# Four-stage conditioned residual chain (RNN, batch softmax weighting, dense tanh, GRU) as a chunked raw-Bass pipeline with hand-placed semaphores

A Trainium2 kernel in raw Bass, reviewed for correctness before it was run.

## The reference

~~~python
import numpy as np
import jax
import jax.numpy as jnp
def _softmax(x, axis=-1):
    return jax.nn.softmax(x, axis=axis)
def _gelu(x):
    return jax.nn.gelu(x, approximate=True)
def _silu(x):
    return jax.nn.silu(x)
def _sigmoid(x):
    return jax.nn.sigmoid(x)
def _layernorm(x, axis=-1, eps=1e-05):
    m = jnp.mean(x, axis=axis, keepdims=True)
    v = jnp.var(x, axis=axis, keepdims=True)
    return (x - m) / jnp.sqrt(v + eps)
def _scatter_add(tgt, idx, src, axis=0):
    return tgt.at[idx].add(src)
def _segment_sum(src, seg, n):
    return jax.ops.segment_sum(src, seg, n)
kernel_name = 'mk_cond_resid_d4_seqx_r2_62f061'
def setup_inputs(seed: int=0):
    np.random.seed(seed)
    _w = jnp.asarray
    def _rec_inputs():
        import jax
        import jax.numpy as jnp
        _rk = jax.random.key(seed)
        x = -0.000125 + 0.9999 * jax.random.normal(jax.random.fold_in(_rk, 1), (2, 2048, 512), jnp.float32)
        _lenS = 2048 - jax.random.randint(jax.random.fold_in(_rk, 7), (2,), 0, max(1, 2048 // 4) + 1, jnp.int32)
        _lenS2 = 2048 - jax.random.randint(jax.random.fold_in(_rk, 8), (2,), 0, max(1, 2048 // 4) + 1, jnp.int32)
        cond_1024 = -0.00493535 + 1.00056 * jax.random.normal(jax.random.fold_in(_rk, 11), (2, 512), jnp.float32)
        return (x, cond_1024)
    x, cond_1024 = _rec_inputs()
    def _L0_cond_setup():
        import jax, jax.numpy as jnp
        import numpy as np
        N, T, D, H = (64, 256, 512, 512)
        key = jax.random.key(seed)
        k1, k2, k3, k4 = jax.random.split(key, 4)
        x = jax.random.normal(k1, (N, T, D), dtype=jnp.float32)
        h0 = jax.random.normal(k2, (N, H), dtype=jnp.float32)
        Wx = jax.random.normal(k3, (D, H), dtype=jnp.float32) / np.sqrt(D)
        Wh = jax.random.normal(k4, (H, H), dtype=jnp.float32) / np.sqrt(H)
        b = jnp.zeros((H,), dtype=jnp.float32)
        return {'x': x, 'h0': h0, 'Wx': Wx, 'Wh': Wh, 'b': b}
    _L0_cond_all = _L0_cond_setup()
    _L0_cond_in = {k: v for k, v in _L0_cond_all.items() if k in ('Wx', 'Wh', 'b')}
    del _L0_cond_all
    def _L1_cond_setup():
        import jax, jax.numpy as jnp
        import numpy as np
        key = jax.random.key(seed)
        k1, k2 = jax.random.split(key)
        B, S, D = (32, 1024, 512)
        query = jax.random.normal(k1, (B, D), dtype=jnp.float32)
        values = jax.random.normal(k2, (B, S, D), dtype=jnp.float32)
        return {'query': query, 'values': values}
    _L1_cond_all = _L1_cond_setup()
    _L1_cond_in = {k: v for k, v in _L1_cond_all.items() if k in ()}
    del _L1_cond_all
    def _L2_cond_setup():
        import jax, jax.numpy as jnp
        import numpy as np
        B, S, I, H = (16, 1024, 512, 512)
        key = jax.random.key(seed)
        ks = jax.random.split(key, 6)
        scale_ih = 1.0 / np.sqrt(I)
        scale_hh = 1.0 / np.sqrt(H)
        return {'x': jax.random.normal(ks[0], (B, S, I), dtype=jnp.float32), 'hx': jax.random.normal(ks[1], (B, H), dtype=jnp.float32), 'W_ih': jax.random.normal(ks[2], (H, I), dtype=jnp.float32) * scale_ih, 'W_hh': jax.random.normal(ks[3], (H, H), dtype=jnp.float32) * scale_hh, 'b_ih': jax.random.normal(ks[4], (H,), dtype=jnp.float32) * scale_ih, 'b_hh': jax.random.normal(ks[5], (H,), dtype=jnp.float32) * scale_hh}
    _L2_cond_all = _L2_cond_setup()
    _L2_cond_in = {k: v for k, v in _L2_cond_all.items() if k in ('W_ih', 'W_hh', 'b_ih', 'b_hh')}
    del _L2_cond_all
    def _L3_cond_setup():
        import jax, jax.numpy as jnp
        import numpy as np
        INPUT_DIM = 512
        HIDDEN_DIM = 512
        CHUNK_SIZE = 4
        def _linear_params(key, fan_in, fan_out):
            kw, kb = jax.random.split(key)
            bound = 1.0 / np.sqrt(fan_in)
            W = jax.random.uniform(kw, (fan_in, fan_out), jnp.float32, -bound, bound)
            b = jax.random.uniform(kb, (fan_out,), jnp.float32, -bound, bound)
            return (W, b)
        def _gru_forward(x, h0, Wz, bz, Wr, br, Wh, bh, Wp, bp):
            B, T, D = x.shape
            t = jnp.arange(T)
            do_prop = ((t + 1) % CHUNK_SIZE == 0) & (t < T - 1)
            xs = jnp.transpose(x, (1, 0, 2))
            def step(h, inp):
                x_t, prop = inp
                comb = jnp.concatenate([x_t, h], axis=-1)
                z = jax.nn.sigmoid(comb @ Wz + bz)
                r = jax.nn.sigmoid(comb @ Wr + br)
                comb2 = jnp.concatenate([x_t, r * h], axis=-1)
                h_cand = jnp.tanh(comb2 @ Wh + bh)
                h_new = (1.0 - z) * h + z * h_cand
                h_next = jnp.where(prop, jnp.tanh(h_new @ Wp + bp), h_new)
                return (h_next, h_new)
            _, ys = jax.lax.scan(step, h0, (xs, do_prop))
            return jnp.transpose(ys, (1, 0, 2))
        key = jax.random.key(seed)
        ks = jax.random.split(key, 6)
        x = jax.random.normal(ks[0], (64, 256, INPUT_DIM), jnp.float32)
        h0 = jax.random.normal(ks[1], (64, HIDDEN_DIM), jnp.float32)
        Wz, bz = _linear_params(ks[2], INPUT_DIM + HIDDEN_DIM, HIDDEN_DIM)
        Wr, br = _linear_params(ks[3], INPUT_DIM + HIDDEN_DIM, HIDDEN_DIM)
        Wh, bh = _linear_params(ks[4], INPUT_DIM + HIDDEN_DIM, HIDDEN_DIM)
        Wp, bp = _linear_params(ks[5], HIDDEN_DIM, HIDDEN_DIM)
        return {'x': x, 'h0': h0, 'Wz': Wz, 'bz': bz, 'Wr': Wr, 'br': br, 'Wh': Wh, 'bh': bh, 'Wp': Wp, 'bp': bp}
    _L3_cond_all = _L3_cond_setup()
    _L3_cond_in = {k: v for k, v in _L3_cond_all.items() if k in ('Wz', 'bz', 'Wr', 'br', 'Wh', 'bh', 'Wp', 'bp')}
    del _L3_cond_all
    return {'x': x, 'cond_1024': cond_1024, 'L0_cond_Wx': _L0_cond_in['Wx'], 'L0_cond_Wh': _L0_cond_in['Wh'], 'L0_cond_b': _L0_cond_in['b'], 'L2_cond_W_ih': _L2_cond_in['W_ih'], 'L2_cond_W_hh': _L2_cond_in['W_hh'], 'L2_cond_b_ih': _L2_cond_in['b_ih'], 'L2_cond_b_hh': _L2_cond_in['b_hh'], 'L3_cond_Wz': _L3_cond_in['Wz'], 'L3_cond_bz': _L3_cond_in['bz'], 'L3_cond_Wr': _L3_cond_in['Wr'], 'L3_cond_br': _L3_cond_in['br'], 'L3_cond_Wh': _L3_cond_in['Wh'], 'L3_cond_bh': _L3_cond_in['bh'], 'L3_cond_Wp': _L3_cond_in['Wp'], 'L3_cond_bp': _L3_cond_in['bp']}
def reference(x, cond_1024, L0_cond_Wx, L0_cond_Wh, L0_cond_b, L2_cond_W_ih, L2_cond_W_hh, L2_cond_b_ih, L2_cond_b_hh, L3_cond_Wz, L3_cond_bz, L3_cond_Wr, L3_cond_br, L3_cond_Wh, L3_cond_bh, L3_cond_Wp, L3_cond_bp):
    import jax
    import jax.numpy as jnp
    def _L0_cond_ref(x, h0, Wx, Wh, b):
        import jax, jax.numpy as jnp
        import numpy as np
        N, T, D, H = (64, 256, 512, 512)
        xw = jnp.einsum('ntd,dh->nth', x, Wx) + b
        def step(prev_h, xw_t):
            next_h = jnp.tanh(prev_h @ Wh + xw_t)
            return (next_h, next_h)
        _, hs = jax.lax.scan(step, h0, jnp.swapaxes(xw, 0, 1))
        return jnp.swapaxes(hs, 0, 1)
    def _L1_cond_ref(query, values):
        import jax, jax.numpy as jnp
        import numpy as np
        D = query.shape[-1]
        weights = jnp.einsum('bd,bsd->bs', query, values) / jnp.sqrt(jnp.asarray(D, query.dtype))
        weights = jax.nn.softmax(weights, axis=0)
        return values * weights[..., None]
    def _L2_cond_ref(x, hx, W_ih, W_hh, b_ih, b_hh):
        import jax, jax.numpy as jnp
        import numpy as np
        B, S, I, H = (16, 1024, 512, 512)
        h_term = hx @ W_hh.T + b_hh + b_ih
        x_term = jnp.einsum('bsi,hi->bsh', x, W_ih)
        out = jnp.tanh(x_term + h_term[:, None, :])
        return out
    def _L3_cond_ref(x, h0, Wz, bz, Wr, br, Wh, bh, Wp, bp):
        import jax, jax.numpy as jnp
        import numpy as np
        INPUT_DIM = 512
        HIDDEN_DIM = 512
        CHUNK_SIZE = 4
        def _linear_params(key, fan_in, fan_out):
            kw, kb = jax.random.split(key)
            bound = 1.0 / np.sqrt(fan_in)
            W = jax.random.uniform(kw, (fan_in, fan_out), jnp.float32, -bound, bound)
            b = jax.random.uniform(kb, (fan_out,), jnp.float32, -bound, bound)
            return (W, b)
        def _gru_forward(x, h0, Wz, bz, Wr, br, Wh, bh, Wp, bp):
            B, T, D = x.shape
            t = jnp.arange(T)
            do_prop = ((t + 1) % CHUNK_SIZE == 0) & (t < T - 1)
            xs = jnp.transpose(x, (1, 0, 2))
            def step(h, inp):
                x_t, prop = inp
                comb = jnp.concatenate([x_t, h], axis=-1)
                z = jax.nn.sigmoid(comb @ Wz + bz)
                r = jax.nn.sigmoid(comb @ Wr + br)
                comb2 = jnp.concatenate([x_t, r * h], axis=-1)
                h_cand = jnp.tanh(comb2 @ Wh + bh)
                h_new = (1.0 - z) * h + z * h_cand
                h_next = jnp.where(prop, jnp.tanh(h_new @ Wp + bp), h_new)
                return (h_next, h_new)
            _, ys = jax.lax.scan(step, h0, (xs, do_prop))
            return jnp.transpose(ys, (1, 0, 2))
        return _gru_forward(x, h0, Wz, bz, Wr, br, Wh, bh, Wp, bp)
    x = x + _L0_cond_ref(x, cond_1024, L0_cond_Wx, L0_cond_Wh, L0_cond_b)
    x = x + _L1_cond_ref(cond_1024, x)
    x = x + _L2_cond_ref(x, cond_1024, L2_cond_W_ih, L2_cond_W_hh, L2_cond_b_ih, L2_cond_b_hh)
    x = x + _L3_cond_ref(x, cond_1024, L3_cond_Wz, L3_cond_bz, L3_cond_Wr, L3_cond_br, L3_cond_Wh, L3_cond_bh, L3_cond_Wp, L3_cond_bp)
    return x
_drawn_inputs = setup_inputs
def setup_inputs(seed=0):
    import zlib
    import numpy as np
    out = dict(_drawn_inputs(seed))
    spreads = {'L0_cond_b': (0.0, 0.1)}
    factors = {'L2_cond_b_ih': 5.846,
     'L2_cond_b_hh': 5.589,
     'L3_cond_bz': 45.051,
     'L3_cond_Wr': 36.7,
     'L3_cond_br': 64.0,
     'L3_cond_bh': 8.0,
     'L3_cond_bp': 8.0}
    for name, (base, spread) in spreads.items():
        noise = np.random.default_rng([zlib.crc32(name.encode()), seed]).standard_normal(out[name].shape)
        drawn = base * np.exp(spread * noise) if base else spread * noise
        out[name] = jnp.asarray(drawn.astype(out[name].dtype))
    for name, factor in factors.items():
        out[name] = (out[name] * factor).astype(out[name].dtype)
    return out
~~~

## The kernel

A first version; none has passed the check yet.

The kernel runs the four residual layers in one pass over 128 chunks of 16 time steps. In each iteration the RNN works on chunk i, the softmax and dense layers on chunk i-1, and the GRU on chunk i-2, so that the two recurrences overlap. Features are laid out so that four column-tiled matmuls into the four quadrants of a PSUM bank, followed by one 32x32-block Vector transpose, return every product in the layout of its input. The GRU blend is a two-element scan per feature, and sigmoids are written as scaled tanh so that ScalarE needs only tanh and exp.

~~~python
import concourse.bass as bass
from concourse import mybir
from contextlib import ExitStack
B, T, D = 2, 2048, 512
P = 128
QUAD = 32
NJ = P // QUAD
KT = D // P
STEPS = QUAD // B
ROWS = STEPS * B
CHUNKS = T // STEPS
PROP = 4
LAG = 2
GROUPS = STEPS // PROP
def cond_resid_kernel(nc, xT, condT, w_rnn_x, w_rnn_h, b_rnn, w_ih, w_hh, b_ih, b_hh,
                      w_rc_x, w_z_x, w_r_h, w_z_h, w_c_h, b_r, b_c, b_z, w_p, b_p, out):
    fp32 = mybir.dt.float32
    ALU = mybir.AluOpType
    ACT = mybir.ActivationFunctionType
    ctx = ExitStack()
    with ctx:
        def sb(name, *free):
            return ctx.enter_context(nc.sbuf_tensor(name, [P, *free], fp32))[:]
        def sem(name):
            return ctx.enter_context(nc.semaphore(name))
        rnn_x = sb("rnn_x", KT, D)
        rnn_h = sb("rnn_h", KT, D)
        ih = sb("ih", KT, D)
        hh = sb("hh", KT, D)
        rc_x = sb("rc_x", KT, NJ, 2 * P)
        z_x = sb("z_x", KT, D)
        r_h = sb("r_h", KT, D)
        z_h = sb("z_h", KT, D)
        c_h = sb("c_h", KT, D)
        prop_w = sb("prop_w", KT, D)
        bias_rnn = sb("bias_rnn", KT)
        bias_ih = sb("bias_ih", KT)
        bias_hh = sb("bias_hh", KT)
        bias_rcz = sb("bias_rcz", 3 * KT)
        bias_p = sb("bias_p", KT)
        cond = sb("cond", KT, B)
        ones = sb("ones", QUAD)
        x_next = sb("x_next", KT, ROWS)
        x_mid = sb("x_mid", KT, ROWS)
        rnn_hist = sb("rnn_hist", KT, ROWS)
        rnn_in_new = sb("rnn_in_new", KT, ROWS)
        rnn_in = sb("rnn_in", KT, ROWS)
        gates_new = sb("gates_new", 3 * KT, ROWS)
        gates_in = sb("gates_in", 3 * KT, ROWS)
        x1 = sb("x1", KT, ROWS)
        qx = sb("qx", KT, ROWS)
        qx_half = sb("qx_half", 2, ROWS)
        qx_sum = sb("qx_sum", ROWS)
        logit = sb("logit", ROWS)
        top = sb("top", STEPS)
        shifted = sb("shifted", ROWS)
        expd = sb("expd", ROWS)
        denom = sb("denom", STEPS)
        inv = sb("inv", STEPS)
        weight = sb("weight", ROWS)
        weight1 = sb("weight1", ROWS)
        x2 = sb("x2", KT, ROWS)
        mid_T = sb("mid_T", KT, ROWS)
        mid_pre = sb("mid_pre", KT, ROWS)
        mid_tanh = sb("mid_tanh", KT, ROWS)
        x3_new = sb("x3_new", KT, ROWS)
        x3 = sb("x3", KT, ROWS)
        y = sb("y", KT, ROWS)
        h_term = sb("h_term", KT, B)
        h_term_a = sb("h_term_a", KT, B)
        h_term_T = sb("h_term_T", KT, QUAD)
        r_T = sb("r_T", KT, QUAD)
        z_T = sb("z_T", KT, QUAD)
        c_T = sb("c_T", KT, QUAD)
        l_T = sb("l_T", KT, QUAD)
        p_T = sb("p_T", KT, QUAD)
        r_pre, z_pre, c_pre, l_pre, p_pre = (sb(n, KT, B) for n in ("r_pre", "z_pre", "c_pre", "l_pre", "p_pre"))
        r_tanh, z_tanh = sb("r_tanh", KT, B), sb("z_tanh", KT, B)
        h_half = sb("h_half", KT, B)
        rh = sb("rh", KT, B)
        one_less_z = sb("one_less_z", KT, B)
        h_prop = sb("h_prop", KT, B)
        scan_mul = sb("scan_mul", KT, B, 2)
        scan_add = sb("scan_add", KT, B, 2)
        gru_hist = sb("gru_hist", STEPS, KT, B, 2)
        def bank(name):
            return ctx.enter_context(nc.psum_tensor(name, [P, 512], fp32))
        ps_r, ps_z, ps_c, ps_l, ps_p, ps_logit, ps_mid, ps_proj = (
            bank(n) for n in ("ps_r", "ps_z", "ps_c", "ps_l", "ps_p", "ps_logit", "ps_mid", "ps_proj"))
        loaded_rnn, loaded_ih, loaded_gru = sem("loaded_rnn"), sem("loaded_ih"), sem("loaded_gru")
        x_next_loaded, x_mid_loaded, stored = sem("x_next_loaded"), sem("x_mid_loaded"), sem("stored")
        banks_clear, ones_set, states_set = sem("banks_clear"), sem("ones_set"), sem("states_set")
        h_term_product, h_term_T_done = sem("h_term_product"), sem("h_term_T_done")
        h_term_a_done, h_term_ready = sem("h_term_a_done"), sem("h_term_ready")
        l_product, l_T_done, l_pre_done, l_ready = (sem(n) for n in ("l_product", "l_T_done", "l_pre_done", "l_ready"))
        r_product, r_T_done, r_pre_done, r_tanh_done = (sem(n) for n in ("r_product", "r_T_done", "r_pre_done", "r_tanh_done"))
        z_product, z_T_done, z_pre_done, z_tanh_done = (sem(n) for n in ("z_product", "z_T_done", "z_pre_done", "z_tanh_done"))
        c_product, c_T_done, c_pre_done, c_tanh_done = (sem(n) for n in ("c_product", "c_T_done", "c_pre_done", "c_tanh_done"))
        h_half_done, rh_ready, z_done, one_less_z_done, kept_done, h_ready = (
            sem(n) for n in ("h_half_done", "rh_ready", "z_done", "one_less_z_done", "kept_done", "h_ready"))
        p_product, p_T_done, p_pre_done, p_ready = (sem(n) for n in ("p_product", "p_T_done", "p_pre_done", "p_ready"))
        x1_done, qx_done, qx_half_done, qx_sum_done = (sem(n) for n in ("x1_done", "qx_done", "qx_half_done", "qx_sum_done"))
        logit_product, logit_done, top_done, shifted_done = (sem(n) for n in ("logit_product", "logit_done", "top_done", "shifted_done"))
        expd_done, denom_done, inv_done, weight_done = (sem(n) for n in ("expd_done", "denom_done", "inv_done", "weight_done"))
        weight1_done, x2_done, mid_product, mid_T_done = (sem(n) for n in ("weight1_done", "x2_done", "mid_product", "mid_T_done"))
        mid_pre_done, mid_tanh_done, x3_new_done, rc_in_product = (sem(n) for n in ("mid_pre_done", "mid_tanh_done", "x3_new_done", "rc_in_product"))
        rc_in_T_done, z_in_product, z_in_T_done, rnn_in_product = (sem(n) for n in ("rc_in_T_done", "z_in_product", "z_in_T_done", "rnn_in_product"))
        rnn_in_T_done, rnn_in_ready, rc_in_ready, z_in_ready = (sem(n) for n in ("rnn_in_T_done", "rnn_in_ready", "rc_in_ready", "z_in_ready"))
        y_ready, x3_ready = sem("y_ready"), sem("x3_ready")
        def after(engine, semaphore, count):
            if not isinstance(count, int) or count > 0:
                engine.wait_ge(semaphore, count)
        def parts(i):
            if not isinstance(i, int):
                return True, True, True, True
            return i < CHUNKS, 1 <= i <= CHUNKS, LAG <= i, i + 1 < CHUNKS
        def last_step(i, u):
            return isinstance(i, int) and i == CHUNKS + LAG - 1 and u == STEPS - 1
        def all_iterations(engine, iteration):
            for i in range(LAG):
                iteration(i)
            with engine.Fori(LAG, CHUNKS - 1) as i:
                iteration(i)
            for i in range(CHUNKS - 1, CHUNKS + LAG):
                iteration(i)
        block = ctx.enter_context(nc.Block())
        @block.sync
        def _(sp):
            sp.dma_start(x_next[:, :, :], xT[0, :, :, :]).then_inc(x_next_loaded, 16)
            for tile, dram in ((rnn_x, w_rnn_x), (cond, condT), (bias_rnn, b_rnn), (rnn_h, w_rnn_h)):
                sp.dma_start(tile, dram).then_inc(loaded_rnn, 16)
            sp.dma_start(x_mid[:, :, :], xT[0, :, :, :]).then_inc(x_mid_loaded, 16)
            for tile, dram in ((hh, w_hh), (bias_ih, b_ih), (bias_hh, b_hh), (ih, w_ih)):
                sp.dma_start(tile, dram).then_inc(loaded_ih, 16)
            for tile, dram in ((rc_x, w_rc_x), (z_x, w_z_x), (bias_rcz[:, 0:KT], b_r), (bias_rcz[:, KT:2 * KT], b_c),
                               (bias_rcz[:, 2 * KT:3 * KT], b_z), (bias_p, b_p), (r_h, w_r_h), (z_h, w_z_h),
                               (c_h, w_c_h), (prop_w, w_p)):
                sp.dma_start(tile, dram).then_inc(loaded_gru, 16)
            def iteration(i):
                rnn, mid, gru, proj = parts(i)
                if proj:
                    sp.wait_ge(rnn_in_product, i + 1)
                    sp.dma_start(x_next[:, :, :], xT[i + 1, :, :, :]).then_inc(x_next_loaded, 16)
                if mid and (not isinstance(i, int) or i < CHUNKS):
                    sp.wait_ge(x1_done, i)
                    sp.dma_start(x_mid[:, :, :], xT[i, :, :, :]).then_inc(x_mid_loaded, 16)
                if gru:
                    sp.wait_ge(y_ready, i - LAG + 1)
                    sp.dma_start(out[i - LAG, :, :, :], y[:, :, :]).then_inc(stored, 16)
            all_iterations(sp, iteration)
            sp.wait_ge(stored, 16 * CHUNKS)
        @block.gpsimd
        def _(pool):
            tt = nc.gpsimd.tensor_tensor
            nc.gpsimd.memset(ones[:, :], 1.0).then_inc(ones_set, 1)
            def bias_rows(bias, blocks):
                return bias.unsqueeze(2).to_broadcast([P, blocks, ROWS])
            def rnn_input(chunk):
                pool.wait_ge(rnn_in_T_done, chunk + 1)
                after(pool, l_pre_done, STEPS * chunk)
                tt(rnn_in[:, :, :], rnn_in_new[:, :, :], bias_rows(bias_rnn[:, :], KT), ALU.add).then_inc(rnn_in_ready, 1)
            pool.wait_ge(loaded_rnn, 16 * 4)
            rnn_input(0)
            pool.wait_ge(loaded_ih, 16 * 4)
            pool.wait_ge(h_term_T_done, 1)
            tt(h_term_a[:, :, :], h_term_T[:, :, 0:B], bias_hh[:, :].unsqueeze(2).to_broadcast([P, KT, B]), ALU.add).then_inc(h_term_a_done, 1)
            pool.wait_ge(h_term_a_done, 1)
            tt(h_term[:, :, :], h_term_a[:, :, :], bias_ih[:, :].unsqueeze(2).to_broadcast([P, KT, B]), ALU.add).then_inc(h_term_ready, 1)
            pool.wait_ge(h_term_ready, 1)
            pool.wait_ge(loaded_gru, 16 * 10)
            def by_time(tile):
                return tile.rearrange("p k (t b) -> p k t b", b=B)
            def iteration(i):
                rnn, mid, gru, proj = parts(i)
                if mid:
                    pool.wait_ge(l_ready, STEPS * i)
                    pool.wait_ge(x_mid_loaded, 16 * i)
                    tt(x1[:, :, :], x_mid[:, :, :], rnn_hist[:, :, :], ALU.add).then_inc(x1_done, 1)
                    pool.wait_ge(x1_done, i)
                    for k in range(KT):
                        last = tt(qx[:, k, :].rearrange("p (t b) -> p t b", b=B), x1[:, k, :].rearrange("p (t b) -> p t b", b=B),
                                  cond[:, k, :].unsqueeze(1).to_broadcast([P, STEPS, B]), ALU.mult)
                    last.then_inc(qx_done, 1)
                    pool.wait_ge(qx_done, i)
                    tt(qx_half[:, :, :], qx[:, 0:2, :], qx[:, 2:4, :], ALU.add).then_inc(qx_half_done, 1)
                    pool.wait_ge(qx_half_done, i)
                    tt(qx_sum[:, :], qx_half[:, 0, :], qx_half[:, 1, :], ALU.add).then_inc(qx_sum_done, 1)
                    pool.wait_ge(top_done, i)
                    pair = logit[:, :].rearrange("p (t b) -> p t b", b=B)
                    tt(shifted[:, :].rearrange("p (t b) -> p t b", b=B), pair, top[:, :].unsqueeze(2).to_broadcast([P, STEPS, B]),
                       ALU.subtract).then_inc(shifted_done, 1)
                    pool.wait_ge(expd_done, i)
                    epair = expd[:, :].rearrange("p (t b) -> p t b", b=B)
                    tt(denom[:, :], epair[:, :, 0], epair[:, :, 1], ALU.add).then_inc(denom_done, 1)
                    pool.wait_ge(inv_done, i)
                    tt(weight[:, :].rearrange("p (t b) -> p t b", b=B), epair, inv[:, :].unsqueeze(2).to_broadcast([P, STEPS, B]),
                       ALU.mult).then_inc(weight_done, 1)
                    pool.wait_ge(weight_done, i)
                    nc.gpsimd.tensor_scalar(weight1[:, :], weight[:, :], 1.0, None, ALU.add).then_inc(weight1_done, 1)
                    pool.wait_ge(weight1_done, i)
                    tt(x2[:, :, :], x1[:, :, :], weight1[:, :].unsqueeze(1).to_broadcast([P, KT, ROWS]), ALU.mult).then_inc(x2_done, 1)
                    pool.wait_ge(mid_T_done, i)
                    for k in range(KT):
                        last = tt(mid_pre[:, k, :].rearrange("p (t b) -> p t b", b=B), mid_T[:, k, :].rearrange("p (t b) -> p t b", b=B),
                                  h_term[:, k, :].unsqueeze(1).to_broadcast([P, STEPS, B]), ALU.add)
                    last.then_inc(mid_pre_done, 1)
                    pool.wait_ge(mid_tanh_done, i)
                    tt(x3_new[:, :, :], x2[:, :, :], mid_tanh[:, :, :], ALU.add).then_inc(x3_new_done, 1)
                    pool.wait_ge(rc_in_T_done, i)
                    if gru:
                        pool.wait_ge(c_pre_done, STEPS * (i - LAG + 1))
                    tt(gates_in[:, 0:2 * KT, :], gates_new[:, 0:2 * KT, :], bias_rows(bias_rcz[:, 0:2 * KT], 2 * KT), ALU.add).then_inc(rc_in_ready, 1)
                    pool.wait_ge(z_in_T_done, i)
                    tt(gates_in[:, 2 * KT:, :], gates_new[:, 2 * KT:, :], bias_rows(bias_rcz[:, 2 * KT:], KT), ALU.add).then_inc(z_in_ready, 1)
                if gru:
                    pool.wait_ge(h_ready, STEPS * (i - LAG + 1))
                    after(pool, stored, 16 * (i - LAG))
                    for k in range(KT):
                        last = tt(y[:, k, :].rearrange("p (t b) -> p t b", b=B), x3[:, k, :].rearrange("p (t b) -> p t b", b=B),
                                  gru_hist[:, :, k, :, 1], ALU.add)
                    last.then_inc(y_ready, 1)
                    pool.wait_ge(y_ready, i - LAG + 1)
                if mid:
                    nc.gpsimd.tensor_copy(x3[:, :, :], x3_new[:, :, :]).then_inc(x3_ready, 1)
                    pool.wait_ge(x3_ready, i)
                if proj:
                    rnn_input(i + 1)
            all_iterations(pool, iteration)
        @block.tensor
        def _(pe):
            def product(psum, rows, stationary, weights, width=P):
                for k in range(KT):
                    for j in range(NJ):
                        last = nc.tensor.matmul(psum[QUAD * j:QUAD * j + rows, 0:width], stationary(k), weights(k, j),
                                                start=(k == 0), stop=(k == KT - 1))
                return last
            def columns(w):
                return lambda k, j: w[:, k, P * j:P * (j + 1)]
            def project_rnn_input(chunk):
                pe.wait_ge(x_next_loaded, 16 * (chunk + 1))
                after(pe, rnn_in_T_done, chunk)
                product(ps_proj, ROWS, lambda k: x_next[:, k, :], columns(rnn_x)).then_inc(rnn_in_product, 1)
            pe.wait_ge(banks_clear, 1)
            pe.wait_ge(loaded_rnn, 16 * 4)
            project_rnn_input(0)
            pe.wait_ge(loaded_ih, 16 * 4)
            product(ps_mid, B, lambda k: cond[:, k, :], columns(hh)).then_inc(h_term_product, 1)
            pe.wait_ge(states_set, 2)
            pe.wait_ge(ones_set, 1)
            def iteration(i):
                rnn, mid, gru, proj = parts(i)
                for u in range(STEPS):
                    t_rnn = STEPS * i + u
                    t_gru = STEPS * (i - LAG) + u
                    props = GROUPS * (i - LAG) + u // PROP
                    if gru:
                        if u == 0 and isinstance(i, int) is False:
                            pe.wait_ge(loaded_gru, 16 * 10)
                        if u % PROP == 0:
                            pe.wait_ge(p_ready, props)
                            state = lambda k: h_prop[:, k, :]
                        else:
                            pe.wait_ge(h_ready, t_gru)
                            state = lambda k: gru_hist[:, u - 1, k, :, 1]
                        product(ps_r, B, state, columns(r_h)).then_inc(r_product, 1)
                        product(ps_z, B, state, columns(z_h)).then_inc(z_product, 1)
                        pe.wait_ge(rh_ready, t_gru + 1)
                        product(ps_c, B, lambda k: rh[:, k, :], columns(c_h)).then_inc(c_product, 1)
                    if rnn:
                        after(pe, l_ready, t_rnn)
                        at = B * ((u - 1) % STEPS)
                        product(ps_l, B, lambda k: rnn_hist[:, k, at:at + B], columns(rnn_h)).then_inc(l_product, 1)
                    if mid and u == 1:
                        pe.wait_ge(qx_sum_done, i)
                        for j in range(NJ):
                            last = nc.tensor.matmul(ps_logit[QUAD * j:QUAD * (j + 1), 0:ROWS], ones[:, :], qx_sum[:, :], start=True, stop=True)
                        last.then_inc(logit_product, 1)
                    if u % PROP == PROP - 1:
                        if gru and not last_step(i, u):
                            pe.wait_ge(h_ready, t_gru + 1)
                            product(ps_p, B, lambda k: gru_hist[:, u, k, :, 1], columns(prop_w)).then_inc(p_product, 1)
                        if mid and u == PROP - 1:
                            pe.wait_ge(x2_done, i)
                            product(ps_mid, ROWS, lambda k: x2[:, k, :], columns(ih)).then_inc(mid_product, 1)
                        if mid and u == 2 * PROP - 1:
                            pe.wait_ge(x3_new_done, i)
                            product(ps_mid, ROWS, lambda k: x3_new[:, k, :], lambda k, j: rc_x[:, k, j, :], 2 * P).then_inc(rc_in_product, 1)
                        if mid and u == 3 * PROP - 1:
                            pe.wait_ge(rc_in_T_done, i)
                            product(ps_mid, ROWS, lambda k: x3_new[:, k, :], columns(z_x)).then_inc(z_in_product, 1)
                        if proj and u == STEPS - 1:
                            project_rnn_input(i + 1)
            all_iterations(pe, iteration)
        @block.vector
        def _(dve):
            tt = nc.vector.tensor_tensor
            for psum in (ps_r, ps_z, ps_c, ps_l, ps_p, ps_logit, ps_mid, ps_proj):
                last = nc.vector.memset(psum[:, :], 0.0)
            last.then_inc(banks_clear, 1)
            nc.vector.memset(scan_mul[:, :, :, :], 0.0).then_inc(banks_clear, 1)
            dve.wait_ge(banks_clear, 2)
            def transposed(tile, psum, blocks=KT):
                return nc.vector.transpose(tile, psum[:, 0:P * blocks // KT])
            def flat(tile):
                return tile.rearrange("p k r -> p (k r)")
            dve.wait_ge(rnn_in_product, 1)
            transposed(flat(rnn_in_new[:, :, :]), ps_proj).then_inc(rnn_in_T_done, 1)
            dve.wait_ge(loaded_rnn, 16 * 4)
            nc.vector.tensor_copy(rnn_hist[:, :, ROWS - B:ROWS], cond[:, :, :]).then_inc(states_set, 1)
            nc.vector.tensor_copy(h_prop[:, :, :], cond[:, :, :]).then_inc(states_set, 1)
            dve.wait_ge(h_term_product, 1)
            transposed(flat(h_term_T[:, :, :]), ps_mid).then_inc(h_term_T_done, 1)
            dve.wait_ge(states_set, 2)
            dve.wait_ge(loaded_gru, 16 * 10)
            def rnn_pre(i, u):
                t = STEPS * i + u
                dve.wait_ge(l_product, t + 1)
                transposed(flat(l_T[:, :, :]), ps_l).then_inc(l_T_done, 1)
                dve.wait_ge(l_T_done, t + 1)
                if u == 0:
                    dve.wait_ge(rnn_in_ready, i + 1)
                tt(l_pre[:, :, :], l_T[:, :, 0:B], rnn_in[:, :, B * u:B * (u + 1)], ALU.add).then_inc(l_pre_done, 1)
            def iteration(i):
                rnn, mid, gru, proj = parts(i)
                for u in range(STEPS):
                    t = STEPS * (i - LAG) + u
                    props = GROUPS * (i - LAG) + u // PROP
                    rows = slice(B * u, B * (u + 1))
                    if gru:
                        if u % PROP == 0:
                            after(dve, p_ready, props)
                            state = h_prop[:, :, :]
                        else:
                            dve.wait_ge(h_ready, t)
                            state = gru_hist[:, u - 1, :, :, 1]
                        nc.vector.tensor_scalar(h_half[:, :, :], state, 0.5, None, ALU.mult).then_inc(h_half_done, 1)
                    if rnn and u % PROP:
                        rnn_pre(i, u - 1)
                    if mid and u == 2:
                        dve.wait_ge(logit_product, i)
                        nc.vector.tensor_scalar(logit[:, :], ps_logit[:, 0:ROWS], float(D) ** -0.5, None, ALU.mult).then_inc(logit_done, 1)
                        dve.wait_ge(logit_done, i)
                        pair = logit[:, :].rearrange("p (t b) -> p t b", b=B)
                        tt(top[:, :], pair[:, :, 0], pair[:, :, 1], ALU.max).then_inc(top_done, 1)
                    if mid and u == 3:
                        dve.wait_ge(denom_done, i)
                        nc.vector.reciprocal(inv[:, :], denom[:, :]).then_inc(inv_done, 1)
                    if gru:
                        dve.wait_ge(r_product, t + 1)
                        transposed(flat(r_T[:, :, :]), ps_r).then_inc(r_T_done, 1)
                        if u == 0:
                            dve.wait_ge(rc_in_ready, i - 1)
                        dve.wait_ge(r_T_done, t + 1)
                        tt(r_pre[:, :, :], r_T[:, :, 0:B], gates_in[:, 0:KT, rows], ALU.add).then_inc(r_pre_done, 1)
                        dve.wait_ge(h_half_done, t + 1)
                        dve.wait_ge(r_tanh_done, t + 1)
                        nc.vector.scalar_tensor_tensor(rh[:, :, :], r_tanh[:, :, :], 1.0, h_half[:, :, :], ALU.add, ALU.mult).then_inc(rh_ready, 1)
                        dve.wait_ge(z_product, t + 1)
                        transposed(flat(z_T[:, :, :]), ps_z).then_inc(z_T_done, 1)
                        if u == 0:
                            dve.wait_ge(z_in_ready, i - 1)
                        dve.wait_ge(z_T_done, t + 1)
                        tt(z_pre[:, :, :], z_T[:, :, 0:B], gates_in[:, 2 * KT:3 * KT, rows], ALU.add).then_inc(z_pre_done, 1)
                        dve.wait_ge(z_tanh_done, t + 1)
                        nc.vector.tensor_scalar(one_less_z[:, :, :], z_tanh[:, :, :], -0.5, 0.5, ALU.mult, ALU.add).then_inc(one_less_z_done, 1)
                        nc.vector.tensor_scalar(scan_mul[:, :, :, 1], z_tanh[:, :, :], 0.5, 0.5, ALU.mult, ALU.add).then_inc(z_done, 1)
                        dve.wait_ge(one_less_z_done, t + 1)
                        tt(scan_add[:, :, :, 1], one_less_z[:, :, :], state, ALU.mult).then_inc(kept_done, 1)
                        dve.wait_ge(c_product, t + 1)
                        transposed(flat(c_T[:, :, :]), ps_c).then_inc(c_T_done, 1)
                        dve.wait_ge(c_T_done, t + 1)
                        tt(c_pre[:, :, :], c_T[:, :, 0:B], gates_in[:, KT:2 * KT, rows], ALU.add).then_inc(c_pre_done, 1)
                        dve.wait_ge(z_done, t + 1)
                        dve.wait_ge(kept_done, t + 1)
                        if u == 0:
                            after(dve, y_ready, i - LAG)
                        dve.wait_ge(c_tanh_done, t + 1)
                        nc.vector.tensor_tensor_scan(gru_hist[:, u, :, :, :].rearrange("p k b s -> p (k b s)"),
                                                     scan_mul[:, :, :, :].rearrange("p k b s -> p (k b s)"),
                                                     scan_add[:, :, :, :].rearrange("p k b s -> p (k b s)"),
                                                     0.0, ALU.mult, ALU.add).then_inc(h_ready, 1)
                    if u % PROP == PROP - 1:
                        if rnn:
                            rnn_pre(i, u)
                        if gru and not last_step(i, u):
                            dve.wait_ge(p_product, props + 1)
                            transposed(flat(p_T[:, :, :]), ps_p).then_inc(p_T_done, 1)
                            dve.wait_ge(p_T_done, props + 1)
                            tt(p_pre[:, :, :], p_T[:, :, 0:B], bias_p[:, :].unsqueeze(2).to_broadcast([P, KT, B]), ALU.add).then_inc(p_pre_done, 1)
                        if mid and u == PROP - 1:
                            dve.wait_ge(mid_product, i)
                            transposed(flat(mid_T[:, :, :]), ps_mid).then_inc(mid_T_done, 1)
                        if mid and u == 2 * PROP - 1:
                            dve.wait_ge(rc_in_product, i)
                            transposed(flat(gates_new[:, 0:2 * KT, :]), ps_mid, 2 * KT).then_inc(rc_in_T_done, 1)
                        if mid and u == 3 * PROP - 1:
                            dve.wait_ge(z_in_product, i)
                            transposed(flat(gates_new[:, 2 * KT:, :]), ps_mid).then_inc(z_in_T_done, 1)
                        if proj and u == STEPS - 1:
                            dve.wait_ge(rnn_in_product, i + 2)
                            transposed(flat(rnn_in_new[:, :, :]), ps_proj).then_inc(rnn_in_T_done, 1)
            all_iterations(dve, iteration)
        @block.scalar
        def _(act):
            def rnn_tanh(i, u):
                act.wait_ge(l_pre_done, STEPS * i + u + 1)
                if u == 0 and not (isinstance(i, int) and i == 0):
                    act.wait_ge(x1_done, i)
                nc.scalar.activation(rnn_hist[:, :, B * u:B * (u + 1)], l_pre[:, :, :], ACT.Tanh).then_inc(l_ready, 1)
            def iteration(i):
                rnn, mid, gru, proj = parts(i)
                for u in range(STEPS):
                    t = STEPS * (i - LAG) + u
                    props = GROUPS * (i - LAG) + u // PROP
                    if rnn and u % PROP:
                        rnn_tanh(i, u - 1)
                    if mid and u == PROP:
                        act.wait_ge(mid_pre_done, i)
                        nc.scalar.activation(mid_tanh[:, :, :], mid_pre[:, :, :], ACT.Tanh).then_inc(mid_tanh_done, 1)
                    if gru:
                        act.wait_ge(r_pre_done, t + 1)
                        nc.scalar.activation(r_tanh[:, :, :], r_pre[:, :, :], ACT.Tanh, scale=0.5).then_inc(r_tanh_done, 1)
                        act.wait_ge(z_pre_done, t + 1)
                        nc.scalar.activation(z_tanh[:, :, :], z_pre[:, :, :], ACT.Tanh, scale=0.5).then_inc(z_tanh_done, 1)
                        act.wait_ge(c_pre_done, t + 1)
                        nc.scalar.activation(scan_add[:, :, :, 0], c_pre[:, :, :], ACT.Tanh).then_inc(c_tanh_done, 1)
                    if mid and u == 2:
                        act.wait_ge(shifted_done, i)
                        nc.scalar.activation(expd[:, :], shifted[:, :], ACT.Exp).then_inc(expd_done, 1)
                    if u % PROP == PROP - 1:
                        if rnn:
                            rnn_tanh(i, u)
                        if gru and not last_step(i, u):
                            act.wait_ge(p_pre_done, props + 1)
                            nc.scalar.activation(h_prop[:, :, :], p_pre[:, :, :], ACT.Tanh).then_inc(p_ready, 1)
            all_iterations(act, iteration)
def kernel(**inputs):
    import numpy as np
    import concourse.bacc as bacc
    from concourse.bass_utils import run_bass_kernel_spmd
    a = {k: np.asarray(v) for k, v in inputs.items()}
    def by_feature(w):
        rest = w.shape[1:]
        w = w.reshape(NJ, KT, QUAD, *rest)
        return np.ascontiguousarray(np.swapaxes(w, 1, 2).reshape(P, KT, *rest))
    Wr, Wz, Wh = a["L3_cond_Wr"], a["L3_cond_Wz"], a["L3_cond_Wh"]
    rc = np.stack([Wr[:D].reshape(D, NJ, P), Wh[:D].reshape(D, NJ, P)], axis=2).reshape(D, NJ, 2 * P)
    x = a["x"].reshape(B, CHUNKS, STEPS, NJ, KT, QUAD).transpose(1, 3, 5, 4, 2, 0)
    x = np.ascontiguousarray(x.reshape(CHUNKS, P, KT, ROWS))
    arrays = {
        "xT": x, "condT": by_feature(a["cond_1024"].T),
        "w_rnn_x": by_feature(a["L0_cond_Wx"]), "w_rnn_h": by_feature(a["L0_cond_Wh"]), "b_rnn": by_feature(a["L0_cond_b"]),
        "w_ih": by_feature(a["L2_cond_W_ih"].T), "w_hh": by_feature(a["L2_cond_W_hh"].T),
        "b_ih": by_feature(a["L2_cond_b_ih"]), "b_hh": by_feature(a["L2_cond_b_hh"]),
        "w_rc_x": by_feature(rc), "w_z_x": by_feature(Wz[:D]),
        "w_r_h": by_feature(Wr[D:]), "w_z_h": by_feature(Wz[D:]), "w_c_h": by_feature(Wh[D:]),
        "b_r": by_feature(a["L3_cond_br"]), "b_c": by_feature(a["L3_cond_bh"]), "b_z": by_feature(a["L3_cond_bz"]),
        "w_p": by_feature(a["L3_cond_Wp"]), "b_p": by_feature(a["L3_cond_bp"]),
    }
    nc = bacc.Bacc("TRN2", target_bir_lowering=False, num_devices=1)
    args = [nc.dram_tensor(name, v.shape, mybir.dt.from_np(v.dtype), kind="ExternalInput").ap() for name, v in arrays.items()]
    args.append(nc.dram_tensor("y_out", (CHUNKS, P, KT, ROWS), mybir.dt.float32, kind="ExternalOutput").ap())
    cond_resid_kernel(nc, *args)
    got = run_bass_kernel_spmd(nc, [arrays], core_ids=[0]).results[0]["y_out"]
    got = got.reshape(CHUNKS, NJ, QUAD, KT, STEPS, B).transpose(5, 0, 4, 1, 3, 2)
    return np.ascontiguousarray(got.reshape(B, T, D))
~~~

## The check

The check is the build for the chip, then a run in the instruction-level simulator with its race detector on. The run must end, and the outputs must be finite and agree with the reference within bounds. The ways it can end:

A. it passes
B. a data race: two accesses to the same memory (SBUF, PSUM or DRAM) that nothing orders, a PSUM bank conflict among them
C. a semaphore race: a wait that different increments can meet, or an increment or clear that is not ordered with a wait and can change what the wait sees
D. deadlock or hang: instructions wait on each other for ever, whether the build finds the cycle, the simulator stops, or the run times out
E. NaN or inf turns up in an output or on the way
F. wrong values: finite, but they differ from the reference by more than the check allows
G. a read of memory that was never written or still holds another tile's data, or an access out of bounds
H. the build refuses the kernel: no space, an operand or instruction that the hardware rules do not allow, or a check of the builder such as low-precision accumulation
I. the chip stops the program with an error

## The review, before the run

**Layout.** `by_feature` puts feature 128j+32k+q at partition 32j+q, slot k. `product` writes output columns 128j..128j+127 into quadrant j. The block transpose moves column 32k+q of row r to partition 32j+q, slot k, column r, which is the input layout again. The `rc` stacking gives blocks 0–3 for r and 4–7 for the candidate, matching `bias_rcz` and the `gates_in` slices. The host transposes of x and y are inverse, and the `arrays` order matches the signature.

**PSUM.** Eight [128,512] fp32 tensors use eight banks. Products with 2 rows leave rows 2–31 of each quadrant unwritten, yet the transpose reads them. The memsets behind `banks_clear` cover those rows.

In `product`, k is outer and j inner, so four accumulation groups are open in one bank. The Trainium skill's PSUM page says that a first matmul clears written-bits per bank and 32-partition quadrant. The four starts at k=0 therefore do not disturb each other.

`ps_mid` has four uses: h_term, mid, rc and z. Each later product waits on a semaphore downstream of the previous transpose: `x2_done`, `x3_new_done`, `rc_in_T_done`, then `z_in_T_done` through the pool. `ps_proj` is guarded by `after(pe, rnn_in_T_done, chunk)`. The gate banks are guarded through `h_ready` or `p_ready`.

**Buffers used again across chunks.**
- `rnn_hist`: ACT waits `x1_done, i` at u=0 before overwriting chunk i-1. Safe.
- `rnn_in`: the pool waits `l_pre_done, STEPS * chunk`. Safe.
- `rnn_in_new`: DVE has waited `rnn_in_ready, i + 1` earlier in the same iteration. Safe.
- `gates_in`: the pool waits `c_pre_done` for 16(i-1), the whole of chunk i-2. The last z_pre is earlier on DVE. Safe.
- `gates_new`: DVE waits `rc_in_ready` and `z_in_ready` at i-1 in u=0, before the u=7 and u=11 transposes. Safe.
- `gru_hist`: DVE waits `y_ready, i - LAG` at u=0. Safe.
- `y`: guarded by `stored`. `x_mid` and `x_next` are guarded by `x1_done` and `rnn_in_product`. One transfer per semaphore is in flight; the shared `loaded_*` semaphores are awaited only at their totals, 64, 64 and 160.
- `x3`: copied after `y_ready` is awaited. Safe.

**Same-engine hazards.** The skill's VectorE page says that program order alone does not make a same-engine read-after-write safe. Every such DVE pair has a wait, such as `r_T_done`, `one_less_z_done`, `z_done`, `kept_done`, `logit_done`, `h_half_done`. The pool pairs have them too, or a chain through PE and DVE, as with x2 to x3_new through `mid_T_done`. ACT and DVE write alternate elements of `scan_add`, which are disjoint. The ACT write also waits for a later DVE instruction.

**Counts.** The loop covers i=2..126, with 0, 1 and 127..129 peeled. x_mid loads total 1+127=128, and the last wait is 16·128. x_next loads total 128. At i=2 the register waits on `p_ready`, `y_ready` and `stored` ask for 0 and pass. The final p step is dropped by `last_step` on PE, DVE and ACT alike. PE has no loaded_gru wait at i=1, but `x3_new_done` comes from a pool that has waited for all 160.

**Deadlock.** PE step u needs the RNN tanh of u-1. DVE and ACT do that at the start of step u, or at the end of step u-1 when u%4 is 0. Exp at the end of ACT step 2 needs `top` from early DVE step 2, and DVE step 3 needs denom after that exp. ACT at u=4 needs `mid_T`, which ends DVE step 3. No cycle appears.

**Numerics.** Everything is fp32. The maximum is subtracted before exp, the scan multiplies finite values by 0, and the gate identities are right. Both recurrences look contracting at these scales.

**Space.** The weights take about 88 KiB per partition, and there are 69 semaphores.

**Least trusted.** `product` depends on column tiles at start partitions up to 96, on per-quadrant written-bits, and on one increment standing for sixteen matmuls. The unsignalled memsets and pool k-loops rely on the same in-order completion. Register-valued waits and DMA indices inside `Fori` are the other build risk.

A 69%, B 9%, C 3%, D 4%, E 1%, F 5%, G 2%, H 6%, I 1%.

Forecast: A

## The result

The version passed the check.

## Why

The only evidence is one pass of the whole check. No run with a wait left out is shown, so the counterfactuals below are read from the code and were not run.

**PSUM groups.** `product` opens four accumulation groups in one bank, because k is the outer loop and j the inner. Each group writes `psum[QUAD * j:QUAD * j + rows, 0:width]`, its own 32-partition quadrant, and a start clears written-bits only in the quadrants it writes, as the review cites. Packing the four outputs at disjoint columns of one quadrant, with the same `start=(k == 0)`, would have let a later start clear an earlier group's bits. On a chip the k=1 product would then have overwritten that partial sum.

**Rows never written by a matmul.** Products with B rows write 2 of 32 rows, but the 32x32 transpose reads all 32. The memsets before `last.then_inc(banks_clear, 1)` fill the rest, and PE waits for them. Without them the transpose would read PSUM that was never written, case G.

**`rnn_hist` across chunks.** In iteration i the pool reads all of chunk i-1 into `x1`, while ACT starts chunk i. Only `act.wait_ge(x1_done, i)` at u=0 orders them. `rnn_in_ready` for chunk i comes at the end of pool iteration i-1, before that read, so it would not have covered it.

**`gru_hist` across chunks.** The pool reads chunk i-3 for `y` late in iteration i-1, after it has signalled `rc_in_ready` and `z_in_ready`. Those two waits on DVE therefore do not protect the history. `after(dve, y_ready, i - LAG)` does. Dropping it would be a race, case B.

**`gates_in` and the nearest thing to a cycle.** From i=2 on, pool iteration i writes the gate inputs of chunk i-1 only after `pool.wait_ge(c_pre_done, STEPS * (i - LAG + 1))`, which is all 16 steps of chunk i-2. Those steps run in iteration i itself. PE, at u=11, waits for `rc_in_T_done`, which DVE signals at the end of u=7, and not for `rc_in_ready`.

Had PE waited for `rc_in_ready, i` at u=11, it would have held back the products of steps 12 to 15. The pool would have waited for their `c_pre` while PE waited for the pool. That is a deadlock at i=2, the first iteration with both `mid` and `gru`. At i=1 `gru` is false and the pool's wait is absent.

**Counts.** The loop runs i=2 to 126, with 0, 1 and 127 to 129 peeled. Loads of `x_next` are 1+127=128, loads of `x_mid` are 1+127=128, and stores run for i=2 to 129, again 128. That matches `sp.wait_ge(stored, 16 * CHUNKS)`. The last propagation is skipped by the same `last_step` test on PE, DVE and ACT. Leaving the test off PE alone would add a product that nothing reads. Leaving it off DVE alone would hang on `p_product`.

**Arithmetic.** The scan sees multiplier 0 with addend tanh(c), then multiplier z with addend (1-z)h. Its second element is z·tanh(c) + (1-z)·h, as in the reference. The GRU state crosses chunk boundaries only through `h_prop`, since 16 is a multiple of `PROP`.

The evidence does not settle how much margin the values have, nor which of the many waits are redundant.

## On a chip

The pass does not measure in-order completion on silicon, on which one increment for sixteen column-tiled matmuls rests; the Trainium skill's TensorE page reports that matmuls complete in program order, which supports it. The accuracy of the chip's tanh table over 2048 dependent steps, that of its exp table, and the speed, are not shown by anything above; a chip run is not run.

## The review in hindsight

The forecast was right. The steps that decided it were the per-quadrant reading of the start flag and the list under "Buffers used again across chunks", where each reuse was closed by a named wait at the correct trip. The load totals of 128 and the shared `last_step` test closed the count questions.

There are two real gaps. The deadlock paragraph says "No cycle appears" after tracing the RNN step, the softmax chain and the dense tanh's `mid_T`. It did not trace the pool's wait on `c_pre_done` for a whole chunk against PE's waits at u=7 and u=11, which is the place closest to a cycle. Reading the PE lines `pe.wait_ge(x3_new_done, i)` and `pe.wait_ge(rc_in_T_done, i)` beside the pool's wait, before which the pool signals `x3_new_done`, would have closed it.

"Both recurrences look contracting at these scales" was asserted without numbers, although `L3_cond_Wr` is multiplied by 36.7 and makes the reset gate steep. The pass shows that the values agreed, but not that this argument is the reason.

## What to carry to other kernels

In a multi-engine pipeline with hand-placed semaphores, check for each buffer reused across trips that the wait fires after the last reader of the old data, and not merely after an earlier signal from the same engine. Where one engine waits for a whole chunk of another's steps, check that nothing those steps need waits for a signal that the engine gives after that wait. When several accumulation groups are open at once in a PSUM bank, check that each start lies in its own 32-partition quadrant, and that rows read but not produced by a matmul were written once beforehand.
